# A change to a kernel

A Trainium2 kernel in raw Bass. Each change is traced through the code before it is run; then its result is given, and at the end why.

## The inputs

From the reference program:

~~~python
kernel_name = 'mk_gnn_preln_d1_gnn_r64_88fd55'
~~~

The reference program's inputs, by name, type and shape:

~~~text
x: float32 [50000, 256]
src: int32 [12500]
dst: int32 [12500]
L0_gnn_Wq: float32 [256, 256]
L0_gnn_Wk: float32 [256, 256]
L0_gnn_Wv: float32 [256, 256]
L0_gnn_Wo_w: float32 [256, 256]
L0_gnn_Wo_b: float32 [256]
L0_gnn_ln1_g: float32 [256]
L0_gnn_ln1_b: float32 [256]
L0_gnn_ln2_g: float32 [256]
L0_gnn_ln2_b: float32 [256]
L0_gnn_ffn_w1: float32 [256, 512]
L0_gnn_ffn_b1: float32 [512]
L0_gnn_ffn_w2: float32 [512, 256]
L0_gnn_ffn_b2: float32 [256]
~~~

## The kernel

This version passes the check below. Parts that the changes do not touch are left out, as marked.

~~~python
import numpy as np
import concourse.bass as bass
from concourse import mybir
from contextlib import ExitStack
N, E, D, H, F = 50000, 12500, 256, 8, 512
P = 128
KD = D // P
KF = F // P
HD = D // H
SCALE = HD ** -0.5
LN_EPS = 1e-5
SUM_EPS = 1e-8
GT = 4
GR = GT * P
EG = -(-E // GR)
# ... lines 16 to 18 left out
NG = -(-N // GR)
NFILL = 2 * EG
FR = -(-N // (P * NFILL))
NP = P * NFILL * FR
# ... lines 23 to 29 left out
class Step:
    def __init__(self, c, i=None, unroll=1):
        self.c, self.i, self.unroll = c, i, unroll
    def __add__(self, d):
        return Step(self.c + d, self.i, self.unroll)
    def exists(self, n):
        return self.i is not None or 0 <= self.c < n
    def times(self, k, extra=0):
        return k * self.c + extra if self.i is None else self.i * (k * self.unroll) + (k * self.c + extra)
    def after(self, k):
        assert self.i is None or self.c >= k
        return self.c >= k
    def use(self, ring, k=1, extra=0):
        c = self.c // ring + 1
        return k * c + extra if self.i is None else self.i * (k * (self.unroll // ring)) + (k * c + extra)
# ... lines 45 to 52 left out
def hold(engine, semaphore, value, passed):
    engine.wait_ge(semaphore, value)
    engine.sem_inc(passed, 1)
def score_stage(nc, x, ends_cols, wq, wk, wv, wo_b, vt, score_dram, agg_dram):
    with ExitStack() as ctx:
        def sb(name, shape, dt=f32):
            return ctx.enter_context(nc.sbuf_tensor(name, shape, dt))
        def sem(name):
            return ctx.enter_context(nc.semaphore(name))
        ident = sb("a_ident", [P, P])
# ... lines 63 to 69 left out
        stats = sb("a_stats", [P, 2, 2, GT, 6])
        mv = sb("a_mv", [P, 2, 2, GT, 2])
        veps = sb("a_veps", [P, 2, 2, GT])
        rstd = sb("a_rstd", [P, 2, 2, GT])
        nmean = sb("a_nmean", [P, 2, 2, GT])
        nmr = sb("a_nmr", [P, 2, 2, GT])
        mhalf = sb("a_mhalf", [P, 2, GT])
# ... lines 77 to 83 left out
        T = ctx.enter_context(nc.psum_tensor("a_T", [P, KD, GR], f32))
# ... lines 85 to 87 left out
        S = ctx.enter_context(nc.psum_tensor("a_S", [P, GR], f32))
# ... lines 89 to 92 left out
        stats_done, mv_done, veps_done, rstd_done, nmr_done = (
            sem("a_stats_done"), sem("a_mv_done"), sem("a_veps_done"), sem("a_rstd_done"), sem("a_nmr_done"))
        h_done = [sem("a_hd_done"), sem("a_hs_done")]
        t_done = [sem("a_td_done"), sem("a_ts_done")]
        hi_done = [sem("a_hid_done"), sem("a_his_done")]
        lo_done = [sem("a_lod_done"), sem("a_los_done")]
# ... lines 99 to 101 left out
        stored = [sem(f"a_stored{r}") for r in range(2)]
        passed, pool_passed = sem("a_passed"), sem("a_pool_passed")
        FIRST, LO, HI = -4, 2, 2 + (EG - 6) // 4 * 4
        with nc.Block() as block:
# ... lines 106 to 110 left out
                def step(s):
                    if s.exists(EG):
                        sp.wait_ge(s_out, s.times(1, 1))
                        sp.dma_start(score_dram[:, bass.ds(s.times(GR), GR)], score[s.c % 2][:])\
                          .then_inc(stored[s.c % 2], 16)
# ... lines 116 to 162 left out
            def _(dve):
# ... lines 164 to 170 left out
                def step(s):
                    g = s + 2
                    if g.exists(EG):
# ... lines 174 to 180 left out
                        for side in range(2):
                            hold(dve, stats_done, g.times(2 * GT, (side + 1) * GT), passed)
                            for j in range(GT):
                                ins = nc.vector.bn_aggr(mv[:, r, side, j, :], stats[:, r, side, j, :])
# ... lines 185 to 203 left out
            def _(act):
# ... lines 205 to 208 left out
                def step(s):
                    if s.exists(EG):
                        for n in range(NFILL // EG):
                            part = table[bass.ds(s.times(NFILL // EG, n), 1)].rearrange("o p r d -> (o p) r d")
# ... lines 213 to 238 left out
                    if g.exists(EG):
# ... lines 240 to 242 left out
                        for side in range(2):
# ... lines 244 to 246 left out
                            for j in range(GT):
                                ins = nc.scalar.activation(h[side][:, j, :], xg[side][g.c % 4][:, j, :], ACT.Relu,
                                                           bias=nmr[:, r, side, j:j + 1], scale=rstd[:, r, side, j:j + 1])
# ... lines 250 to 252 left out
            def _(pe):
                pe.wait_ge(consts, 6)
                pe.wait_ge(w_split, 3)
                def project(out, n, side, c):
                    for k in range(KD):
                        for p, (w, a) in enumerate(((w_hi, ht_hi), (w_hi, ht_lo), (w_lo, ht_hi))):
                            ins = nc.tensor.matmul(out, w[n][:, k, c * P:(c + 1) * P], a[side][:, k, :],
                                                   start=(k == 0 and p == 0), stop=(k == KD - 1 and p == 2))
                    return ins
                def transpose(g, side):
                    pe.wait_ge(h_done[side], g.times(1, 1))
                    if side == 1:
                        pe.wait_ge(lo_done[0], g.times(KD, KD))
                    elif g.after(1):
                        pe.wait_ge(lo_done[1], g.times(KD))
                    for j in range(GT):
                        for k in range(KD):
                            ins = nc.tensor.transpose(T[:, k, j * P:(j + 1) * P],
                                                      h[side][:, j, k * P:(k + 1) * P], ident[:])
                    ins.then_inc(t_done[side], 1)
                def step(s):
# ... lines 274 to 293 left out
                    if s.exists(EG):
# ... lines 295 to 297 left out
                        for k in range(KD):
                            ins = nc.tensor.matmul(S[0:H, :], head_of[:, k, :], prod[:, k, :],
# ... lines 300 to 302 left out
def softmax_stage(nc, dst_windows, score_dram, alpha_dram, cont_dram):
    with ExitStack() as ctx:
        def sb(name, shape, dt=f32):
            return ctx.enter_context(nc.sbuf_tensor(name, shape, dt))
        def sem(name):
            return ctx.enter_context(nc.semaphore(name))
# ... lines 309 to 312 left out
        ident = sb("b_ident", [P, P])
        one = sb("b_one", [1, 1])
        ends = sb("b_ends", [P, 2])
        rows = sb("b_rows", [1, 2, P])
# ... lines 317 to 320 left out
        loaded, consts, dve_done, rows_done, col_done, exp_done, stored = (
# ... lines 322 to 324 left out
        with nc.Block() as block:
# ... lines 326 to 333 left out
            def _(dve):
                n = [0]
                def done(ins):
                    n[0] += 1
                    ins.then_inc(dve_done, 1)
                    dve.wait_ge(dve_done, n[0])
# ... lines 340 to 344 left out
                def scan(number, out, values, op, back):
                    turn = slice(None, None, -1) if back else slice(None)
# ... lines 347 to 352 left out
                    to = carry[:, 0:P] if back else carry[:, 1:P + 1]
# ... lines 354 to 387 left out
            def _(sp):
# ... lines 389 to 391 left out
                sp.dma_start(cont_dram.rearrange("o (c e) -> (o c) e", c=SC), cont[0:SC, 0:SE]).then_inc(stored, 16)
                sp.wait_ge(dve_done, marks["alpha"])
                sp.dma_start(alpha_dram.rearrange("h (c e) -> (h c) e", c=SC), weight[:]).then_inc(stored, 16)
                sp.wait_ge(stored, 32)
def message_stage(nc, dst_cols, next_cols, wo, wo_b, vt, alpha_dram, cont_dram, agg_dram):
    with ExitStack() as ctx:
        def sb(name, shape, dt=f32):
            return ctx.enter_context(nc.sbuf_tensor(name, shape, dt))
        def sem(name):
            return ctx.enter_context(nc.semaphore(name))
# ... lines 402 to 411 left out
        rows = [sb(f"c_rows{r}", [P, GT, D]) for r in range(2)]
        A = [ctx.enter_context(nc.psum_tensor(f"c_A{r}", [P, KD, GR], f32)) for r in range(2)]
        Y = [ctx.enter_context(nc.psum_tensor(f"c_Y{r}", [P, GT, D], f32)) for r in range(2)]
        loaded, consts, same_done, index_done = sem("c_loaded"), sem("c_consts"), sem("c_same_done"), sem("c_index_done")
        group_in = [sem(f"c_group_in{r}") for r in range(2)]
        a_done, msg_done, total_done, y_done, rows_done = (
            sem("c_a_done"), sem("c_msg_done"), sem("c_total_done"), sem("c_y_done"), sem("c_rows_done"))
        scattered = [sem(f"c_scattered{r}") for r in range(2)]
        row_set, passed = sem("c_row_set"), sem("c_passed")
        FIRST, LO, HI = -1, 3, EG - 2
        with nc.Block() as block:
            @block.sync
            def _(sp):
                sp.dma_start(dst[:], dst_cols).then_inc(loaded, 16)
                sp.dma_start(nxt[:], next_cols).then_inc(loaded, 16)
                sp.dma_start(w[:], wo.rearrange("(k p) n -> p k n", p=P)).then_inc(loaded, 16)
                sp.dma_start(bias_row[:], wo_b.broadcast_to([P, D])).then_inc(loaded, 16)
                def step(s):
                    g = s + 1
                    if g.exists(EG):
                        r = g.c % 2
                        if g.after(2):
                            sp.wait_ge(total_done, g.times(KD, -KD))
                        sp.dma_start(alpha[r][:], alpha_dram[:, bass.ds(g.times(GR), GR)]).then_inc(group_in[r], 16)
                        sp.dma_start(cont[r][:], cont_dram[:, bass.ds(g.times(GR), GR)].broadcast_to([P, GR]))\
                          .then_inc(group_in[r], 16)
                pipeline(sp, FIRST, EG, LO, HI, 2, step)
            @block.tensor
            def _(pe):
                pe.wait_ge(consts, 3)
                pe.wait_ge(loaded, 64)
                def step(s):
                    g = s + 1
                    if g.exists(EG):
                        r = g.c % 2
                        pe.wait_ge(group_in[r], g.use(2, 32))
                        if g.after(2):
                            pe.wait_ge(msg_done, g.times(KD, -KD))
                        for c in range(KD):
                            nc.tensor.matmul(A[r][:, c, :], spread[:, c, :], alpha[r][:], start=True, stop=True)\
                                .then_inc(a_done, 1)
                    if s.exists(EG):
                        r = s.c % 2
                        pe.wait_ge(total_done, s.times(KD, KD))
                        if s.after(2):
                            pe.wait_ge(rows_done, s.times(1, -1))
                        for j in range(GT):
                            for k in range(KD):
                                ins = nc.tensor.matmul(Y[r][:, j, :], total[r][:, k, j * P:(j + 1) * P], w[:, k, :],
                                                       start=(k == 0), stop=(k == KD - 1))
                        ins.then_inc(y_done, 1)
                pipeline(pe, FIRST, EG, LO, HI, 2, step)
            @block.vector
            def _(dve):
# ... lines 466 to 468 left out
                nc.vector.scalar_tensor_tensor(row_of[:], same[:], float(SKIP), dst[:], ALU.mult, ALU.add)\
                    .then_inc(index_done, 1)
                def step(s):
                    if s.exists(EG):
                        r = s.c % 2
                        dve.wait_ge(group_in[r], s.use(2, 32))
                        if s.after(2):
                            dve.wait_ge(y_done, s.times(1, -1))
                        for c in range(KD):
                            dve.wait_ge(a_done, s.times(KD, c + 1))
                            nc.vector.tensor_tensor(msg[r][:, c, :], A[r][:, c, :],
                                                    vt[:, c, bass.ds(s.times(GR), GR)], ALU.mult).then_inc(msg_done, 1)
                        for c in range(KD):
                            dve.wait_ge(msg_done, s.times(KD, c + 1))
                            if s.after(1):
                                dve.wait_ge(total_done, s.times(KD, c - 1))
                            before = total[1 - r][:, c, GR - 1:GR] if s.after(1) else 0.0
                            nc.vector.tensor_tensor_scan(total[r][:, c, :], cont[r][:], msg[r][:, c, :], before,
                                                         ALU.mult, ALU.add).then_inc(total_done, 1)
                    g = s + -1
                    if g.exists(EG):
                        r = g.c % 2
                        dve.wait_ge(y_done, g.times(1, 1))
                        if g.after(2):
                            dve.wait_ge(scattered[r], (g + -2).use(2, 16 * GT))
                        nc.vector.tensor_tensor(rows[r][:], Y[r][:], bias_row[:].rearrange("p (j d) -> p j d", j=1)
                                                .broadcast_to([P, GT, D]), ALU.add).then_inc(rows_done, 1)
                pipeline(dve, 0, EG + 1, LO, HI, 2, step)
            @block.gpsimd
            def _(pool):
# ... lines 499 to 504 left out
                                        pattern=[[-P, KD], [-1, P]], channel_multiplier=HD).then_inc(consts, 1)
                pool.wait_ge(index_done, 1)
                def step(s):
                    if s.exists(EG):
                        r = s.c % 2
                        pool.wait_ge(rows_done, s.times(1, 1))
                        nc.gpsimd.tensor_copy(row_now[r][:], row_of[:, bass.ds(s.times(GT), GT)]).then_inc(row_set, 1)
                        hold(pool, row_set, s.times(1, 1), passed)
                        for j in range(GT):
                            nc.gpsimd.indirect_dma_start(
                                agg_dram, bass.IndirectOffsetOnAxis(row_now[r][:, j:j + 1], 0),
                                rows[r][:, j, :], None, bounds_check=N - 1, oob_is_err=False,
                            ).then_inc(scattered[r], 16)
                pipeline(pool, 0, EG, LO, HI, 2, step)
                for r in range(2):
                    pool.wait_ge(scattered[r], 16 * GT * ((EG + 1 - r) // 2))
def node_stage(nc, x, given, w1, w2, out, agg_dram):
    with ExitStack() as ctx:
        def sb(name, shape, dt=f32):
            return ctx.enter_context(nc.sbuf_tensor(name, shape, dt))
        def sem(name):
# ... lines 526 to 576 stand in the diff
            def _(sp):
                sp.dma_start(w1_raw[:], w1.rearrange("(k p) n -> p k n", p=P)).then_inc(w_in, 16)
# ... lines 579 to 598 stand in the diff
            def _(pool):
                nc.gpsimd.memset(ident[:], 0.0).then_inc(consts, 1)
                nc.gpsimd.memset(mhalf[:], -0.5).then_inc(consts, 1)
                pool.wait_ge(consts, 2)
# ... lines 603 to 640 stand in the diff
                def done(ins):
                    n[0] += 1
                    ins.then_inc(prep, 1)
                    dve.wait_ge(prep, n[0])
                dve.wait_ge(w_in, N_IN)
                dve.wait_ge(bias_ps, 1)
                done(nc.vector.tensor_tensor(fb1_col[:], fb1_col[:], FF[:, 0, 0:KF], ALU.add))
                for k in range(KD):
                    done(nc.vector.tensor_scalar(w1_raw[:, k, :], w1_raw[:, k, :], g1_col[:, k:k + 1], None, ALU.mult))
                done(nc.vector.tensor_copy(w1_hi[:], w1_raw[:]))
# ... lines 651 to 772 stand in the diff
                for c in range(KF):
                    for k in range(KD):
                        ins = nc.tensor.matmul(FF[:, 0, c:c + 1], w1_raw[:, k, c * P:(c + 1) * P], b1_col[:, k:k + 1],
                                               start=(k == 0), stop=(k == KD - 1))
# ... lines 777 to 827 stand in the diff
        cont_dram = nc.dram_tensor("cont_scratch", [1, EP], f32).ap()
        agg_dram = nc.dram_tensor("agg_scratch", [NP, D], f32).ap()
        with nc.sbuf_tensor("vt", [P, KD, EP], f32) as vt:
# ... lines 831 to 837 stand in the diff
    import concourse.bacc as _bacc
    from concourse import mybir as _mybir
    from concourse.bass_utils import run_bass_kernel_spmd as _run
    given = {k: _np.asarray(v) for k, v in inputs.items()}
    src, dst = given["src"], given["dst"]
    def columns(a, fill):
        padded = _np.full(EP, fill, a.dtype)
        padded[:E] = a
        return padded.reshape(EG, GT, P).transpose(2, 0, 1)
    ext = _np.full(EP + 2, N, dst.dtype)
    ext[0], ext[-1] = -1, N + 1
    ext[1:E + 1] = dst
    windows = _np.stack([ext[c * SE:c * SE + SE + 2] for c in range(SC)])
    L = "L0_gnn_"
    arrays = dict(
        x=given["x"], ends_cols=_np.stack([columns(dst, 0), columns(src, 0)], axis=2).reshape(P, -1),
        dst_row_cols=_np.ascontiguousarray(ext[1:-1].reshape(EG * GT, P).T),
        next_cols=_np.ascontiguousarray(ext[2:].reshape(EG * GT, P).T),
# ... lines 856 to 866 stand in the diff
        a = _np.ascontiguousarray(a)
        host[f"in_{name}"] = a
        args[name] = nc.dram_tensor(f"in_{name}", a.shape, _mybir.dt.from_np(a.dtype), kind="ExternalInput").ap()
    args["out"] = nc.dram_tensor("out_0", (N, D), _mybir.dt.float32, kind="ExternalOutput").ap()
    program(nc, **args)
    r = _run(nc, [host], core_ids=[0])
    return r.results[0]["out_0"]
~~~

## The check

Each version is built for the chip and then run in the instruction-level simulator with its race detector on. The run must end, and the outputs must be finite and agree with the reference within bounds. A version can fail by a data race, a semaphore race, a deadlock, NaN or inf, wrong values, a read of memory that it has not written, or a refusal by the build. The simulator fills memory that was never written with NaN and refuses most reads of bytes that still belong to an earlier tile.

## Change 1, to the kernel above

~~~diff
--- before.py
+++ after.py
@@ -526,51 +526,59 @@
             return ctx.enter_context(nc.semaphore(name))
         def psum(name, shape):
             return ctx.enter_context(nc.psum_tensor(name, shape, f32))
-        XR, ZR, NR = 8, 4, 4
+        XR, ZR, NR, FB = 8, 4, 4, 3
         w1_raw, w2_raw = sb("d_w1_raw", [P, KD, F]), sb("d_w2_raw", [P, KF, D])
         w1_hi, w1_lo = sb("d_w1_hi", [P, KD, F], f32r), sb("d_w1_lo", [P, KD, F], f32r)
         w2_hi, w2_lo = sb("d_w2_hi", [P, KF, D], f32r), sb("d_w2_lo", [P, KF, D], f32r)
         g1_col, b1_col, fb1_col = sb("d_g1_col", [P, KD]), sb("d_b1_col", [P, KD]), sb("d_fb1_col", [P, KF])
         g2_row, b2_wide = sb("d_g2_row", [P, D]), sb("d_b2_wide", [P, GT, D])
-        res_col = sb("d_res_col", [P, KD])
+        g1_row, res_row, fb2_row = sb("d_g1_row", [P, D]), sb("d_res_row", [P, D]), sb("d_fb2_row", [P, D])
         ident = sb("d_ident", [P, P])
-        mhalf = sb("d_mhalf", [P, GT])
+        mhalf = sb("d_mhalf", [P, 2, GT])
         xt = [sb(f"d_x{r}", [P, GT, D]) for r in range(XR)]
         z = [sb(f"d_z{r}", [P, GT, D]) for r in range(ZR)]
         zn = [sb(f"d_zn{r}", [P, GT, D]) for r in range(2)]
+        u = [sb(f"d_u{r}", [P, GT, D]) for r in range(2)]
         zt_hi, zt_lo = sb("d_zt_hi", [P, KD, GR], f32r), sb("d_zt_lo", [P, KD, GR], f32r)
         act_hi, act_lo = sb("d_act_hi", [P, KF, GR], f32r), sb("d_act_lo", [P, KF, GR], f32r)
-        ut = sb("d_ut", [P, KD, GR])
         o = [sb(f"d_o{r}", [P, GT, D]) for r in range(2)]
-        norm = {n: dict(stats=sb(f"d_stats_{n}", [P, NR, GT, 6]), mv=sb(f"d_mv_{n}", [P, NR, GT, 2]),
-                        veps=sb(f"d_veps_{n}", [P, NR, GT]), rstd=sb(f"d_rstd_{n}", [P, NR, GT]),
-                        nmean=sb(f"d_nmean_{n}", [P, NR, GT]), nmr=sb(f"d_nmr_{n}", [P, NR, GT]), stats_done=sem(f"d_stats_done_{n}"),
-                        mv_done=sem(f"d_mv_done_{n}"), veps_done=sem(f"d_veps_done_{n}"),
-                        rstd_done=sem(f"d_rstd_done_{n}"), nmr_done=sem(f"d_nmr_done_{n}")) for n in "xzy"}
-        FF = psum("d_F", [P, KF, GR])
-        T = FF[:, 0:KD, :]
+        zx_stats, zx_mv = sb("d_zx_stats", [P, NR, 2, GT, 6]), sb("d_zx_mv", [P, NR, 2, GT, 2])
+        zx_nmean, zx_veps = sb("d_zx_nmean", [P, NR, 2, GT]), sb("d_zx_veps", [P, NR, 2, GT])
+        zx_rstd, zx_nmr = sb("d_zx_rstd", [P, NR, 2, GT]), sb("d_zx_nmr", [P, NR, 2, GT])
+        y_stats, y_mv = sb("d_y_stats", [P, 2, GT, 6]), sb("d_y_mv", [P, 2, GT, 2])
+        y_veps, y_rstd = sb("d_y_veps", [P, 2, GT]), sb("d_y_rstd", [P, 2, GT])
+        T, FF = psum("d_T", [P, GR]), psum("d_F", [P, FB, GR])
         Y = [psum(f"d_Y{r}", [P, GT, D]) for r in range(2)]
         w_in, consts, prep, bias_ps = sem("d_w_in"), sem("d_consts"), sem("d_prep"), sem("d_bias_ps")
+        y_open = sem("d_y_open")
         x_in = [sem(f"d_x_in{r}") for r in range(XR)]
         b2_in = [sem(f"d_b2_in{r}") for r in range(XR)]
         agg_in = [sem(f"d_agg_in{r}") for r in range(ZR)]
         stored = [sem(f"d_stored{r}") for r in range(2)]
+        zstats_done, xstats_done, ystats_done = sem("d_zstats_done"), sem("d_xstats_done"), sem("d_ystats_done")
+        zmv_done, xmv_done, ymv_done = sem("d_zmv_done"), sem("d_xmv_done"), sem("d_ymv_done")
+        zx_veps_done, zx_rstd_done, zx_nmr_done = sem("d_zx_veps_done"), sem("d_zx_rstd_done"), sem("d_zx_nmr_done")
+        y_veps_done, y_rstd_done = sem("d_y_veps_done"), sem("d_y_rstd_done")
         h_done, zn_done = sem("d_h_done"), sem("d_zn_done")
+        scaled, u_done, seeded = sem("d_scaled"), sem("d_u_done"), sem("d_seeded")
         t_done, hi_done, lo_done = sem("d_t_done"), sem("d_hi_done"), sem("d_lo_done")
         f_done, gelu_done, ghi_done, glo_done = sem("d_f_done"), sem("d_gelu_done"), sem("d_ghi_done"), sem("d_glo_done")
-        ut_done = sem("d_ut_done")
         ffn_done, centred, o_done = sem("d_ffn_done"), sem("d_centred"), sem("d_o_done")
-        passed, pool_passed = sem("d_passed"), sem("d_pool_passed")
         v = given
         vectors = ((g1_col, v["g1_col"]), (b1_col, v["b1_col"]), (fb1_col, v["fb1_col"]),
                    (g2_row, v["g2"].broadcast_to([P, D])),
                    (b2_wide, v["b2"].rearrange("o (j d) -> o j d", j=1).broadcast_to([P, GT, D])),
-                   (res_col, v["fb2_col"]))
+                   (g1_row, v["g1"].broadcast_to([P, D])), (res_row, v["b1"].broadcast_to([P, D])),
+                   (fb2_row, v["fb2"].broadcast_to([P, D])))
         N_IN = 16 * (2 + len(vectors))
         FIRST, LAST = -6, NG + 1
         PREP = 8
+        def there(g):
+            return 0 <= g < NG
+        def wide(row):
+            return row[:].rearrange("p (j d) -> p j d", j=1).broadcast_to([P, GT, D])
         def rows_of(table, g):
-            at = g.times(GR) if g.i is not None or g.c < NG - 1 else N - GR
+            at = g * GR if g < NG - 1 else N - GR
             return table[bass.ds(at, GR), :].rearrange("(p j) d -> p j d", j=GT)
         with nc.Block() as block:
             @block.sync
@@ -579,20 +587,18 @@
                 sp.dma_start(w2_raw[:], w2.rearrange("(k p) n -> p k n", p=P)).then_inc(w_in, 16)
                 for to, of in vectors:
                     sp.dma_start(to[:], of).then_inc(w_in, 16)
-                def step(s):
+                for s in range(FIRST, LAST):
                     g = s + 6
-                    if g.exists(NG):
-                        if g.after(XR):
-                            sp.wait_ge(o_done, g.times(1, 1 - XR))
-                        sp.dma_start(xt[g.c % XR][:], rows_of(x, g)).then_inc(x_in[g.c % XR], 16)
-                    g = s + -1
-                    if g.exists(NG):
-                        sp.wait_ge(o_done, g.times(1, 1))
-                        if g.i is None and g.c == NG - 1:
-                            sp.wait_ge(stored[(g.c - 1) % 2], (g + -1).use(2, 16))
-                        sp.dma_start(rows_of(out, g), o[g.c % 2][:]).then_inc(stored[g.c % 2], 16)
-                for s in range(FIRST, LAST):
-                    step(Step(s))
+                    if there(g):
+                        if g >= XR:
+                            sp.wait_ge(o_done, g + 1 - XR)
+                        sp.dma_start(xt[g % XR][:], rows_of(x, g)).then_inc(x_in[g % XR], 16)
+                    g = s - 1
+                    if there(g):
+                        sp.wait_ge(o_done, g + 1)
+                        if g == NG - 1:
+                            sp.wait_ge(stored[(g - 1) % 2], 16 * ((g - 1) // 2 + 1))
+                        sp.dma_start(rows_of(out, g), o[g % 2][:]).then_inc(stored[g % 2], 16)
                 for r in range(2):
                     sp.wait_ge(stored[r], 16 * ((NG + 1 - r) // 2))
             @block.gpsimd
@@ -603,38 +609,46 @@
                 nc.gpsimd.affine_select(out=ident[:], in_=ident[:], compare_op=ALU.not_equal, fill=1.0, base=0,
                                         pattern=[[-1, P]], channel_multiplier=1).then_inc(consts, 1)
                 pool.wait_ge(w_in, N_IN)
-                def scales(n, g):
-                    q, r = norm[n], g.c % NR
-                    hold(pool, q["mv_done"], g.times(1, 1), pool_passed)
-                    if n != "y":
-                        nc.gpsimd.tensor_scalar(q["nmean"][:, r], q["mv"][:, r, :, 0], -1.0, 0.0, ALU.mult, ALU.add)
-                    nc.gpsimd.tensor_scalar(q["veps"][:, r], q["mv"][:, r, :, 1], 1.0, LN_EPS, ALU.mult, ALU.add)\
-                        .then_inc(q["veps_done"], 1)
-                    pool.wait_ge(q["veps_done"], g.times(1, 1))
-                    nc.gpsimd.tensor_tensor(q["rstd"][:, r], q["veps"][:, r], mhalf[:], ALU.pow)\
-                        .then_inc(q["rstd_done"], 1)
-                    if n != "y":
-                        pool.wait_ge(q["rstd_done"], g.times(1, 1))
-                        nc.gpsimd.tensor_tensor(q["nmr"][:, r], q["nmean"][:, r], q["rstd"][:, r], ALU.mult)\
-                            .then_inc(q["nmr_done"], 1)
-                def step(s):
+                pool.wait_ge(prep, PREP)
+                turns = 0
+                for s in range(FIRST, LAST):
+                    y, yr = s - 1, (s - 1) % 2
+                    if there(y):
+                        pool.wait_ge(ymv_done, y + 1)
+                        nc.gpsimd.tensor_scalar(y_veps[:, yr], y_mv[:, yr, :, 1], 1.0, LN_EPS, ALU.mult, ALU.add)\
+                            .then_inc(y_veps_done, 1)
+                        pool.wait_ge(y_veps_done, y + 1)
+                        nc.gpsimd.tensor_tensor(y_rstd[:, yr], y_veps[:, yr], mhalf[:, 0], ALU.pow).then_inc(y_rstd_done, 1)
                     g = s + 3
-                    if g.exists(NG):
-                        pool.wait_ge(h_done, g.times(1, 1))
-                        pool.dma_start(z[g.c % ZR][:], rows_of(agg_dram, g), accum_op=ALU.add)\
-                            .then_inc(agg_in[g.c % ZR], 16)
-                        pool.dma_start(xt[g.c % XR][:], b2_wide[:], accum_op=ALU.add).then_inc(b2_in[g.c % XR], 16)
-                    g = s + 4
-                    if g.exists(NG):
-                        scales("x", g)
-                    g = s + -1
-                    if g.exists(NG):
-                        scales("y", g)
-                    g = s + 2
-                    if g.exists(NG):
-                        scales("z", g)
-                for s in range(FIRST, LAST):
-                    step(Step(s))
+                    if there(g):
+                        pool.wait_ge(h_done, g + 1)
+                        pool.dma_start(z[g % ZR][:], rows_of(agg_dram, g), accum_op=ALU.add).then_inc(agg_in[g % ZR], 16)
+                        pool.dma_start(xt[g % XR][:], b2_wide[:], accum_op=ALU.add).then_inc(b2_in[g % XR], 16)
+                    g = s + 1
+                    if there(g):
+                        pool.wait_ge(zn_done, g + 1)
+                        if g >= 2:
+                            pool.wait_ge(seeded, g - 1)
+                        nc.gpsimd.tensor_tensor(u[g % 2][:], zn[g % 2][:], wide(g1_row), ALU.mult).then_inc(scaled, 1)
+                        pool.wait_ge(scaled, g + 1)
+                        nc.gpsimd.tensor_tensor(u[g % 2][:], u[g % 2][:], wide(res_row), ALU.add).then_inc(u_done, 1)
+                    gz, gx = s + 2, s + 5
+                    if there(gz) or there(gx):
+                        r, part = (s - FIRST) % NR, slice(0 if there(gz) else 1, 2 if there(gx) else 1)
+                        if there(gz):
+                            pool.wait_ge(zmv_done, gz + 1)
+                        if there(gx):
+                            pool.wait_ge(xmv_done, gx + 1)
+                        turns += 1
+                        nc.gpsimd.tensor_scalar(zx_nmean[:, r, part], zx_mv[:, r, part, :, 0], -1.0, 0.0, ALU.mult, ALU.add)
+                        nc.gpsimd.tensor_scalar(zx_veps[:, r, part], zx_mv[:, r, part, :, 1], 1.0, LN_EPS, ALU.mult, ALU.add)\
+                            .then_inc(zx_veps_done, 1)
+                        pool.wait_ge(zx_veps_done, turns)
+                        nc.gpsimd.tensor_tensor(zx_rstd[:, r, part], zx_veps[:, r, part], mhalf[:, part], ALU.pow)\
+                            .then_inc(zx_rstd_done, 1)
+                        pool.wait_ge(zx_rstd_done, turns)
+                        nc.gpsimd.tensor_tensor(zx_nmr[:, r, part], zx_nmean[:, r, part], zx_rstd[:, r, part], ALU.mult)\
+                            .then_inc(zx_nmr_done, 1)
             @block.vector
             def _(dve):
                 n = [0]
@@ -651,122 +665,136 @@
                 done(nc.vector.tensor_tensor(w1_lo[:], w1_raw[:], w1_hi[:].bitcast(f32), ALU.subtract))
                 done(nc.vector.tensor_copy(w2_hi[:], w2_raw[:]))
                 done(nc.vector.tensor_tensor(w2_lo[:], w2_raw[:], w2_hi[:].bitcast(f32), ALU.subtract))
-                done(nc.vector.tensor_tensor(res_col[:], res_col[:], b1_col[:], ALU.add))
-                def statistics(name, g, t):
-                    q, r = norm[name], g.c % NR
-                    for j in range(GT):
-                        nc.vector.bn_stats(q["stats"][:, r, j, :], t[:, j, :]).then_inc(q["stats_done"], 1)
-                    hold(dve, q["stats_done"], g.times(GT, GT), passed)
-                    for j in range(GT):
-                        ins = nc.vector.bn_aggr(q["mv"][:, r, j, :], q["stats"][:, r, j, :])
-                    ins.then_inc(q["mv_done"], 1)
+                done(nc.vector.tensor_tensor(res_row[:], res_row[:], fb2_row[:], ALU.add))
                 def low_part(s, c):
-                    dve.wait_ge(ghi_done, s.times(KF, c + 1))
-                    nc.vector.tensor_tensor(act_lo[:, c, :], FF[:, c, :], act_hi[:, c, :].bitcast(f32),
-                                            ALU.subtract).then_inc(glo_done, 1)
-                def step(s):
-                    y = s + -1
-                    q, yr, yn = norm["y"], y.c % 2, y.c % NR
-                    if y.exists(NG):
-                        dve.wait_ge(ffn_done, y.times(1, 1))
-                        statistics("y", y, Y[yr])
-                        dve.wait_ge(q["mv_done"], y.times(1, 1))
+                    if there(s):
+                        dve.wait_ge(ghi_done, KF * s + c + 1)
+                        nc.vector.tensor_tensor(act_lo[:, c, :], FF[:, (KF * s + c) % FB, :], act_hi[:, c, :].bitcast(f32),
+                                                ALU.subtract).then_inc(glo_done, 1)
+                def z_low_part(g, k):
+                    if there(g):
+                        dve.wait_ge(hi_done, KD * g + k + 1)
+                        nc.vector.tensor_tensor(zt_lo[:, k, :], T[:], zt_hi[:, k, :].bitcast(f32), ALU.subtract)\
+                            .then_inc(lo_done, 1)
+                for s in range(FIRST, LAST):
+                    y, yr, r = s - 1, (s - 1) % 2, (s - FIRST) % NR
+                    gz, gx = s + 2, s + 5
+                    def output(rows):
+                        if there(y):
+                            if 0 in rows:
+                                dve.wait_ge(y_rstd_done, y + 1)
+                                dve.wait_ge(b2_in[y % XR], 16 * (y // XR + 1))
+                                if y >= 2:
+                                    dve.wait_ge(stored[yr], 16 * (y // 2))
+                            for j in rows:
+                                dve.wait_ge(centred, GT * y + j + 1)
+                                ins = nc.vector.scalar_tensor_tensor(o[yr][:, j, :], Y[yr][:, j, :], y_rstd[:, yr, j:j + 1],
+                                                                     xt[y % XR][:, j, :], ALU.mult, ALU.add)
+                            if GT - 1 in rows:
+                                ins.then_inc(o_done, 1)
+                    if there(y):
+                        dve.wait_ge(ffn_done, y + 1)
                         for j in range(GT):
-                            nc.vector.scalar_tensor_tensor(Y[yr][:, j, :], Y[yr][:, j, :], q["mv"][:, yn, j, 0:1],
+                            nc.vector.bn_stats(y_stats[:, yr, j, :], Y[yr][:, j, :]).then_inc(ystats_done, 1)
+                        for j in range(GT):
+                            dve.wait_ge(ystats_done, GT * y + j + 1)
+                            ins = nc.vector.bn_aggr(y_mv[:, yr, j, :], y_stats[:, yr, j, :])
+                        ins.then_inc(ymv_done, 1)
+                        dve.wait_ge(ymv_done, y + 1)
+                        for j in range(GT):
+                            nc.vector.scalar_tensor_tensor(Y[yr][:, j, :], Y[yr][:, j, :], y_mv[:, yr, j, 0:1],
                                                            g2_row[:], ALU.subtract, ALU.mult).then_inc(centred, 1)
-                    if s.exists(NG):
-                        low_part(s, 0)
-                    g = s + 2
-                    if g.exists(NG):
-                        dve.wait_ge(agg_in[g.c % ZR], g.use(ZR, 16))
-                        statistics("z", g, z[g.c % ZR])
-                    if s.exists(NG):
-                        low_part(s, 1)
-                        low_part(s, 2)
-                    if y.exists(NG):
-                        dve.wait_ge(q["rstd_done"], y.times(1, 1))
-                        dve.wait_ge(b2_in[y.c % XR], y.use(XR, 16))
-                        dve.wait_ge(centred, y.times(GT, GT))
-                        if y.after(2):
-                            dve.wait_ge(stored[yr], (y + -2).use(2, 16))
+                    low_part(s, 0)
+                    if there(gz):
+                        dve.wait_ge(agg_in[gz % ZR], 16 * (gz // ZR + 1))
                         for j in range(GT):
-                            ins = nc.vector.scalar_tensor_tensor(o[yr][:, j, :], Y[yr][:, j, :], q["rstd"][:, yn, j:j + 1],
-                                                                 xt[y.c % XR][:, j, :], ALU.mult, ALU.add)
-                        ins.then_inc(o_done, 1)
-                    if s.exists(NG):
-                        low_part(s, 3)
-                    g = s + 1
-                    if g.exists(NG):
-                        dve.wait_ge(hi_done, g.times(1, 1))
-                        nc.vector.tensor_tensor(zt_lo[:], T, zt_hi[:].bitcast(f32), ALU.subtract).then_inc(lo_done, 1)
-                    g = s + 5
-                    if g.exists(NG):
-                        dve.wait_ge(x_in[g.c % XR], g.use(XR, 16))
-                        statistics("x", g, xt[g.c % XR])
-                for s in range(FIRST, LAST):
-                    step(Step(s))
+                            nc.vector.bn_stats(zx_stats[:, r, 0, j, :], z[gz % ZR][:, j, :]).then_inc(zstats_done, 1)
+                    if there(gx):
+                        dve.wait_ge(x_in[gx % XR], 16 * (gx // XR + 1))
+                        for j in range(GT // 2):
+                            nc.vector.bn_stats(zx_stats[:, r, 1, j, :], xt[gx % XR][:, j, :]).then_inc(xstats_done, 1)
+                    low_part(s, 1)
+                    if there(gz):
+                        for j in range(GT):
+                            dve.wait_ge(zstats_done, GT * gz + j + 1)
+                            ins = nc.vector.bn_aggr(zx_mv[:, r, 0, j, :], zx_stats[:, r, 0, j, :])
+                        ins.then_inc(zmv_done, 1)
+                    if there(gx):
+                        for j in range(GT // 2, GT):
+                            nc.vector.bn_stats(zx_stats[:, r, 1, j, :], xt[gx % XR][:, j, :]).then_inc(xstats_done, 1)
+                    low_part(s, 2)
+                    if there(gx):
+                        for j in range(GT):
+                            dve.wait_ge(xstats_done, GT * gx + j + 1)
+                            ins = nc.vector.bn_aggr(zx_mv[:, r, 1, j, :], zx_stats[:, r, 1, j, :])
+                        ins.then_inc(xmv_done, 1)
+                    z_low_part(s + 1, 0)
+                    low_part(s, 3)
+                    output((0, 1))
+                    z_low_part(s + 1, 1)
+                    output((2, 3))
             @block.scalar
             def _(act):
                 act.wait_ge(prep, PREP)
-                def normalize(name, g, to, of, j, func=ACT.Identity):
-                    q, r = norm[name], g.c % NR
-                    return nc.scalar.activation(to[:, j, :], of[:, j, :], func, bias=q["nmr"][:, r, j:j + 1],
-                                                scale=q["rstd"][:, r, j:j + 1])
-                def step(s):
-                    def norm_z(tiles):
-                        g = s + 1
-                        if g.exists(NG):
-                            if 0 in tiles:
-                                act.wait_ge(norm["z"]["nmr_done"], g.times(1, 1))
-                                if g.after(2):
-                                    act.wait_ge(t_done, g.times(1, -1))
-                            for j in tiles:
-                                ins = normalize("z", g, zn[g.c % 2], z[g.c % ZR], j)
-                            if GT - 1 in tiles:
+                act.wait_ge(y_open, 1)
+                for s in range(FIRST, LAST):
+                    gz, gx = s + 1, s + 4
+                    def norm_z(rows):
+                        if there(gz):
+                            at = gz - 2 - FIRST
+                            if 0 in rows:
+                                act.wait_ge(zx_nmr_done, at)
+                                if gz >= 2:
+                                    act.wait_ge(t_done, KD * (gz - 1))
+                                    act.wait_ge(scaled, gz - 1)
+                            for j in rows:
+                                ins = nc.scalar.activation(zn[gz % 2][:, j, :], z[gz % ZR][:, j, :], ACT.Identity,
+                                                           bias=zx_nmr[:, at % NR, 0, j:j + 1], scale=zx_rstd[:, at % NR, 0, j:j + 1])
+                            if GT - 1 in rows:
                                 ins.then_inc(zn_done, 1)
-                    def norm_x(tiles):
-                        g = s + 4
-                        if g.exists(NG):
-                            if 0 in tiles:
-                                act.wait_ge(norm["x"]["nmr_done"], g.times(1, 1))
-                            for j in tiles:
-                                ins = normalize("x", g, z[g.c % ZR], xt[g.c % XR], j, ACT.Relu)
-                            if GT - 1 in tiles:
+                    def norm_x(rows):
+                        if there(gx):
+                            at = gx - 5 - FIRST
+                            if 0 in rows:
+                                act.wait_ge(zx_nmr_done, at)
+                            for j in rows:
+                                ins = nc.scalar.activation(z[gx % ZR][:, j, :], xt[gx % XR][:, j, :], ACT.Relu,
+                                                           bias=zx_nmr[:, at % NR, 1, j:j + 1], scale=zx_rstd[:, at % NR, 1, j:j + 1])
+                            if GT - 1 in rows:
                                 ins.then_inc(h_done, 1)
                     def gelu(c):
-                        if s.exists(NG):
-                            act.wait_ge(f_done, s.times(KF, c + 1))
-                            nc.scalar.activation(FF[:, c, :], FF[:, c, :], ACT.Gelu, bias=fb1_col[:, c:c + 1])\
-                                .then_inc(gelu_done, 1)
+                        if there(s):
+                            act.wait_ge(f_done, KF * s + c + 1)
+                            bank = FF[:, (KF * s + c) % FB, :]
+                            nc.scalar.activation(bank, bank, ACT.Gelu, bias=fb1_col[:, c:c + 1]).then_inc(gelu_done, 1)
                     def high_part(c):
-                        if s.exists(NG):
-                            act.wait_ge(gelu_done, s.times(KF, c + 1))
-                            nc.scalar.activation(act_hi[:, c, :], FF[:, c, :], ACT.Identity).then_inc(ghi_done, 1)
+                        if there(s):
+                            act.wait_ge(gelu_done, KF * s + c + 1)
+                            nc.scalar.activation(act_hi[:, c, :], FF[:, (KF * s + c) % FB, :], ACT.Identity).then_inc(ghi_done, 1)
+                    def z_high_part(k):
+                        if there(s + 1):
+                            act.wait_ge(t_done, KD * (s + 1) + k + 1)
+                            nc.scalar.activation(zt_hi[:, k, :], T[:], ACT.Identity).then_inc(hi_done, 1)
                     norm_z((0, 1))
                     gelu(0)
                     norm_z((2,))
                     high_part(0)
                     gelu(1)
                     norm_z((3,))
+                    if there(s):
+                        act.wait_ge(u_done, s + 1)
+                        if s >= 2:
+                            act.wait_ge(o_done, s - 1)
+                        nc.scalar.activation(Y[s % 2][:], u[s % 2][:], ACT.Identity).then_inc(seeded, 1)
                     high_part(1)
                     gelu(2)
-                    norm_x((0,))
                     high_part(2)
                     gelu(3)
-                    norm_x((1,))
+                    z_high_part(0)
                     high_part(3)
-                    g = s + 1
-                    if g.exists(NG):
-                        act.wait_ge(t_done, g.times(1, 1))
-                        nc.scalar.activation(zt_hi[:], T, ACT.Identity).then_inc(hi_done, 1)
-                    norm_x((2, 3))
-                    if g.exists(NG):
-                        act.wait_ge(lo_done, g.times(1, 1))
-                        for k in range(KD):
-                            nc.scalar.activation(ut[:, k, :], T[:, k, :], ACT.Identity, bias=res_col[:, k:k + 1],
-                                                 scale=g1_col[:, k:k + 1]).then_inc(ut_done, 1)
-                for s in range(FIRST, LAST):
-                    step(Step(s))
+                    norm_x((0, 1, 2))
+                    z_high_part(1)
+                    norm_x((3,))
             @block.tensor
             def _(pe):
                 pe.wait_ge(w_in, N_IN)
@@ -777,51 +805,49 @@
                 ins.then_inc(bias_ps, 1)
                 pe.wait_ge(consts, 3)
                 pe.wait_ge(prep, PREP)
-                def step(s):
-                    out = Y[s.c % 2]
-                    if s.exists(NG):
-                        pe.wait_ge(lo_done, s.times(1, 1))
+                for r in range(2):
+                    for j in range(0, GT, 2):
+                        ins = nc.tensor.matmul(Y[r][:, j:j + 2, :], ident[:], w2_raw[:, j:j + 2, :], start=True, stop=True)
+                ins.then_inc(y_open, 1)
+                def transposes(g, k):
+                    if there(g):
+                        if k == 0:
+                            pe.wait_ge(zn_done, g + 1)
+                        if KD * g + k >= 1:
+                            pe.wait_ge(lo_done, KD * g + k)
+                        for j in range(GT):
+                            ins = nc.tensor.transpose(T[:, j * P:(j + 1) * P], zn[g % 2][:, j, k * P:(k + 1) * P], ident[:])
+                        ins.then_inc(t_done, 1)
+                for s in range(FIRST, LAST):
+                    if there(s):
                         for c in range(KF):
-                            if c < KD:
-                                pe.wait_ge(ut_done, s.times(KD, c + 1))
-                            elif s.after(1):
-                                pe.wait_ge(glo_done, s.times(KF, c + 1 - KF))
+                            turn = KF * s + c
+                            if c == 0:
+                                pe.wait_ge(lo_done, KD * (s + 1))
+                            if turn >= FB:
+                                pe.wait_ge(glo_done, turn + 1 - FB)
                             for k in range(KD):
                                 for p, (w, a) in enumerate(((w1_hi, zt_hi), (w1_hi, zt_lo), (w1_lo, zt_hi))):
-                                    ins = nc.tensor.matmul(FF[:, c, :], w[:, k, c * P:(c + 1) * P], a[:, k, :],
+                                    ins = nc.tensor.matmul(FF[:, turn % FB, :], w[:, k, c * P:(c + 1) * P], a[:, k, :],
                                                            start=(k == 0 and p == 0), stop=(k == KD - 1 and p == 2))
                             ins.then_inc(f_done, 1)
-                        if s.after(2):
-                            pe.wait_ge(o_done, s.times(1, -1))
-                        pe.wait_ge(ut_done, s.times(KD, KD))
-                        for j in range(GT):
-                            for k in range(KD):
-                                nc.tensor.matmul(out[:, j, k * P:(k + 1) * P], ut[:, k, j * P:(j + 1) * P], ident[:],
-                                                 is_transpose=True, start=(j % 2 == 0 and k == 0), stop=False,
-                                                 skip_group_check=True)
-                    g = s + 1
-                    if g.exists(NG):
-                        pe.wait_ge(zn_done, g.times(1, 1))
-                        if g.after(1):
-                            pe.wait_ge(glo_done, g.times(KF, KD - KF))
-                        for j in range(GT):
-                            for k in range(KD):
-                                ins = nc.tensor.transpose(T[:, k, j * P:(j + 1) * P],
-                                                          zn[g.c % 2][:, j, k * P:(k + 1) * P], ident[:])
-                        ins.then_inc(t_done, 1)
-                    if s.exists(NG):
-                        for c in range(KF):
-                            pe.wait_ge(glo_done, s.times(KF, c + 1))
+                    transposes(s + 1, 0)
+                    if there(s):
+                        pe.wait_ge(seeded, s + 1)
+                    for c in range(KF):
+                        if there(s):
+                            pe.wait_ge(glo_done, KF * s + c + 1)
                             for j in range(GT):
                                 for a, w in ((act_hi, w2_hi), (act_lo, w2_hi), (act_hi, w2_lo)):
-                                    ins = nc.tensor.matmul(out[:, j, :], a[:, c, j * P:(j + 1) * P], w[:, c, :],
+                                    ins = nc.tensor.matmul(Y[s % 2][:, j, :], a[:, c, j * P:(j + 1) * P], w[:, c, :],
                                                            start=False, stop=(c == KF - 1 and w is w2_lo),
                                                            skip_group_check=True)
+                        if c == 1:
+                            transposes(s + 1, 1)
+                    if there(s):
                         ins.then_inc(ffn_done, 1)
-                for s in range(FIRST, LAST):
-                    step(Step(s))
-def program(nc, x, ends_cols, dst_row_cols, next_cols, dst_windows, wq, wk, wv, wo, wo_b, g2, b2,
-            g1_col, b1_col, fb1_col, fb2_col, w1, w2, out):
+def program(nc, x, ends_cols, dst_row_cols, next_cols, dst_windows, wq, wk, wv, wo, wo_b, g1, b1, fb2, g2, b2,
+            g1_col, b1_col, fb1_col, w1, w2, out):
     with ExitStack() as ctx:
         score_dram = nc.dram_tensor("score_scratch", [H, EP], f32).ap()
         alpha_dram = nc.dram_tensor("alpha_scratch", [H, EP], f32).ap()
@@ -831,7 +857,7 @@
             score_stage(nc, x, ends_cols, wq, wk, wv, wo_b, vt, score_dram, agg_dram)
             softmax_stage(nc, dst_windows, score_dram, alpha_dram, cont_dram)
             message_stage(nc, dst_row_cols, next_cols, wo, wo_b, vt, alpha_dram, cont_dram, agg_dram)
-        vectors = dict(g2=g2, b2=b2, g1_col=g1_col, b1_col=b1_col, fb1_col=fb1_col, fb2_col=fb2_col)
+        vectors = dict(g1=g1, b1=b1, fb2=fb2, g2=g2, b2=b2, g1_col=g1_col, b1_col=b1_col, fb1_col=fb1_col)
         node_stage(nc, x, vectors, w1, w2, out, agg_dram)
 def kernel(**inputs):
     import numpy as _np
@@ -856,11 +882,12 @@
         dst_windows=_np.ascontiguousarray(_np.concatenate([windows] * H)),
         wq=given[L + "Wq"], wk=given[L + "Wk"], wv=given[L + "Wv"], wo=given[L + "Wo_w"],
         wo_b=given[L + "Wo_b"].reshape(1, D),
+        g1=given[L + "ln1_g"].reshape(1, D), b1=given[L + "ln1_b"].reshape(1, D), fb2=given[L + "ffn_b2"].reshape(1, D),
         g2=given[L + "ln2_g"].reshape(1, D), b2=given[L + "ln2_b"].reshape(1, D),
         g1_col=_np.ascontiguousarray(given[L + "ln1_g"].reshape(KD, P).T),
         b1_col=_np.ascontiguousarray(given[L + "ln1_b"].reshape(KD, P).T),
         fb1_col=_np.ascontiguousarray(given[L + "ffn_b1"].reshape(KF, P).T),
-        fb2_col=_np.ascontiguousarray(given[L + "ffn_b2"].reshape(KD, P).T), w1=given[L + "ffn_w1"], w2=given[L + "ffn_w2"])
+        w1=given[L + "ffn_w1"], w2=given[L + "ffn_w2"])
     nc = _bacc.Bacc("TRN2", target_bir_lowering=False, num_devices=1)
     args, host = {}, {}
     for name, a in arrays.items():
~~~

### Trace

**Step 1. Inventory, in diff order.**
- Allocation: FB=3, row vectors `g1_row`/`res_row`/`fb2_row`, `mhalf` gains a dimension, `u` ring of 2, `ut` dropped, `zx_*` rings of 4, `y_*` rings of 2. PSUM is now T, FF with 3 banks, and Y as before. Many semaphores are renamed, `y_open`, `scaled`, `u_done`, `seeded` are new, and the `passed` semaphores go.
- Helpers and sync: integer groups replace `Step`, with the same loads and stores.
- Pool: waits on `prep`, computes y scales and `u`, and does the z and x scales together.
- DVE: `res_row`, separate low parts, a wait per `bn_aggr`, output split in two.
- ACT: `y_open`, three-bank GELU, a seed copy into Y, T halves.
- PE: matmuls that open Y, transposes per k, FFN2 on top of the seed.
- Host: new arguments g1, b1, fb2; `fb2_col` removed.

**Step 2. Space and constants.** T is 2 KiB, FF 3×2 KiB, each Y 4×256×4 = 4 KiB: 1+3+2+2 = 8 banks, exactly full, and no tensor is split mid-bank. SBUF: xt 32, z 16, act 16, weights 24, zn/u/zt/o 32, rows and b2 about 8 KiB, so near 130 KiB. NG = 98. N_IN = 16×10 = 160 matches ten DMAs. The `done` calls are 1+2+1+1+1+1+1 = 8 = PREP. The bias matmul writes `FF[:, 0, c:c+1]`, still inside bank 0, and PE waits on `prep` before reusing it. The host names match the `program` parameters.

**Step 3. Combined scales.** Turns begin at s=-5 (gx=0) and run unbroken to s=95 (gz=97), so after step s `turns` = s+6. ACT at step s uses `at = gz - 2 - FIRST` = s+5, and for x `gx - 5 - FIRST` = s+5: the turn of Pool step s-1. Slot `(s-FIRST) % NR` equals `at % NR`. The slices are 1:2 for s=-5..-3, 0:2 for -2..92, 0:1 for 93..95, so unwritten halves are never read. `mhalf[:, part]` has the same [P, k, 4] shape.

Can Pool overwrite `zx_rstd` while ACT reads it? Pool step s+4 first passes `zn_done` ≥ s+6, from ACT step s+4, beyond the reader at s+1. Near the start, Pool step -1 reuses the slot of -5; `h_done` ≥ 1 was passed at step -3. For `zx_mv`, DVE at s+4 waits `agg_in` for gz=s+6, a DMA Pool issues at s+3, after its `zx_veps_done` wait; `zx_nmean` stands earlier in the same FIFO and touches the same partitions on each core.

**Step 4. Removed holds.** Does losing `hold` lose an order? `bn_aggr` j now waits `GT*g + j + 1`, precisely its own statistic. On Pool `zmv_done`/`xmv_done` stand before nmean and veps; a strict FIFO holds the second behind the first. Pool nmr reads nmean, issued before veps, whose completion gates rstd, whose completion gates nmr. Cores share no partitions here, so the cross-core staleness of consecutive Pool instructions does not arise.

**Step 5. Residual and seed.** Old: T·g1 + (fb2+b1). New: `zn*g1_row`, then `+ res_row`, where res_row = b1+fb2, after `prep` 8. Same value. `scaled` g+1 separates the two Pool ops. `u[g%2]` is rewritten after `seeded` ≥ g-1, the read of g-2. `zn` is rewritten after `t_done` 2(gz-1) and `scaled` gz-1, both covering gz-2.

Would `start=False` add to an ACT-written seed? The Trainium skill's PSUM page says ScalarE writes neither set nor clear the written bits, and a later matmul adds where the bit is set. The opening matmuls write j=0:2 and 2:4 of both Y, 512 fp32 columns per bank, all 128 partitions, start=True. No later start=True names a Y bank; the transposes now target T only. So the bits stay set for all 98 groups, stop having no effect on them. The nonzero seed is therefore kept. ACT waits `y_open`, incremented by the last of the in-order matmuls.

**Step 6. PSUM rings.** FF turn t=4s+c waits `glo_done` t-2, the low part of turn t-3, in the same bank t%3. Turn 3 waits 1; turn 391 waits 389. ACT GELU, ACT copy and DVE subtract are chained by f, gelu, ghi. T: transposes(g,k) wait `lo_done` 2g+k, the preceding use; the first needs none. Y: the seed of s waits `o_done` ≥ s-1, so group s-2 has left; PE waits `seeded` s+1; DVE waits `ffn_done`. No bank is shared by two engines at once.

Is `zt_hi` overwritten while FFN1 of s reads it? `t_done` for s+1 comes from transposes after those matmuls, and matmuls complete in program order. `act_hi[c]` of s follows `f_done` of s, after FFN2 of s-1.

**Step 7. Deadlock.** A middle step s:
- PE c3 needs low(s,0); DVE reaches it after `ffn_done` s, from PE step s-1.
- ACT's seed needs `u_done` s+1 (Pool s-1) and `o_done` s-1 (DVE s-1).
- ACT `z_high_part(0)` needs transposes(s+1,0), which need `zn_done` s+2, already issued in this ACT step.
- DVE z_low(s+1,0) needs that, then low(s,3) needs `high_part(3)`, next on ACT.
- PE transposes(s+1,1) need glo 4s+2 and z_low(s+1,0): both earlier on DVE than z_low(s+1,1).
- DVE output needs `y_rstd_done` s, the first work of Pool step s.
- Pool's u(s+1) needs `seeded` s (ACT s-1); its DMA of s+3 needs `h_done` s+4 (ACT s-1).

Every edge goes backwards in this order. At s=-1 transposes(0,1) are emitted outside `there(s)`, so the start is served; at s=98 y=97 is finished and stored.

**Step 8. DMA and tail.** `stored[yr]` 16·(y//2) is the store of y-2. Group 97 starts at 49488 and overlaps group 96; sync waits `stored[0]` 784 = 16·49 first. xt reuse waits `o_done` g-7. `b2_in` and `agg_in` values are 16·(g//ring+1), and each ring slot's next increment follows the previous wait through `o_done` or `zmv_done`. Single increments cannot mix.

**Step 9. Operand rules.** The Pool ops touch SBUF only. The ACT seed writes fp32 over two banks, 1024 elements, below the 4K limit; the skill does not say that a multi-bank write is refused. In `output`, `ins` is bound in the (2,3) call that increments.

**Step 10. Weighing.** No fault was found. The riskiest access is FFN2 accumulating on the ACT-written Y; `start=True, stop=True` with `y_open`, and the absence of any later start in those banks, closes it. The forecast is that the version passes.

Verdict before the run: it passes the check (chance of passing: 85 in 100).

### Result

The version passed the check. It also gave the right result on a Trainium2 chip.

## Why change 1 passed

A near version deadlocked:

~~~text
DeadlockException: Deadlock detected!
simulate(): machine quiescent with 66 timeline(s) still parked — deadlock:
  core 0 I-12385: parked on SemWait { wait: SyncWait { sync_type: semaphore, id: 198, ant_name: Some("d_zx_nmr_done"), wait_mode: sem_ge_imm, wait_value: Some(5), wait_reg: None }, receive_overhead_ns: 8 }
  core 0 I-15811: parked on SemWait { wait: SyncWait { sync_type: semaphore, id: 202, ant_name: Some("d_zn_done"), wait_mode: sem_ge_imm, wait_value: Some(1), wait_reg: None }, receive_overhead_ns: 29 }
[cut]
~~~

From that version to this one:

~~~diff
--- before.py
+++ after.py
@@ -744,5 +744,5 @@
                             at = gz - 2 - FIRST
                             if 0 in rows:
-                                act.wait_ge(zx_nmr_done, at + 1)
+                                act.wait_ge(zx_nmr_done, at)
                                 if gz >= 2:
                                     act.wait_ge(t_done, KD * (gz - 1))
@@ -757,5 +757,5 @@
                             at = gx - 5 - FIRST
                             if 0 in rows:
-                                act.wait_ge(zx_nmr_done, at + 1)
+                                act.wait_ge(zx_nmr_done, at)
                             for j in rows:
                                 ins = nc.scalar.activation(z[gx % ZR][:, j, :], xt[gx % XR][:, j, :], ACT.Relu,
~~~

The easiest place to break is the handshake between Pool and ACT over the combined scales. Pool step s makes `turns` = s+6. ACT step s uses `at = gz - 2 - FIRST`, or `gx - 5 - FIRST`, both s+5. So `act.wait_ge(zx_nmr_done, at)` asks only for the turn of Pool step s-1, and `at % NR` is the slot which that turn wrote.

The near version waits for `at + 1`, the turn of Pool step s itself. At s=-1, `at` is 4 and the wait is for 5, the value in the message on `d_zx_nmr_done`. Pool makes turn 5 only after `pool.wait_ge(zn_done, g + 1)` with g=0, a wait for 1. That increment comes from ACT's `norm_z` at s=-1, which stands behind the wait for 5. The second printed line, `d_zn_done` at 1, is likely the wait of the first PE transpose; this Pool wait asks for the same value, and the message names no engine. The rule comes from the code: within a step, Pool's `u` work needs ACT's `zn`, so before it raises `zn_done` ACT may need only earlier Pool turns.

The Y seed holds too. By the Trainium skill's PSUM page, ScalarE writes leave the written bits alone, and the opening `start=True` matmuls set them in all four Y banks.

The trace in hindsight. The forecast was right. Step 3 decided it: s+5 is "the turn of Pool step s-1", with the matching slot. 

Step 7 is incomplete. It lists `seeded` and `h_done` for Pool but not `zn_done` s+2 before `u(s+1)`, nor ACT's wait on `zx_nmr_done`. Those two edges form the near version's cycle; here step 3's count makes the second point to Pool s-1, so "Every edge goes backwards" still holds.

The result settles that the build accepts the ACT seed over two banks. The simulator and the chip run each gave right values with FFN2 added to that seed. Step 9 had left the multi-bank write open.

To carry over. When one engine's work for two pipeline offsets is merged under one counter, work out which producer step each wait value names, and check that no wait asks for a turn which the producer reaches only after that consumer's own later increment.
